# A change to a kernel

A Trainium2 kernel in Tile for eight cores. Each change is traced through the code before it is run; then its result is given, and at the end why.

## The inputs

From the reference program:

~~~python
kernel_name = 'mk_audio_tower_d1_tok_audfeat512_r4_164f15'
~~~

The reference program's inputs, by name, type and shape, before any split over the cores:

~~~text
x: bfloat16 [64, 512, 128]
L0_tok_W0: bfloat16 [128, 1024]
L0_tok_b0: bfloat16 [128]
L0_tok_pos0: bfloat16 [1, 127, 128]
L0_tok_W1: bfloat16 [128, 2048]
L0_tok_b1: bfloat16 [128]
L0_tok_pos1: bfloat16 [1, 63, 128]
L0_tok_W2: bfloat16 [128, 4096]
L0_tok_b2: bfloat16 [128]
L0_tok_pos2: bfloat16 [1, 31, 128]
L0_tok_scale_emb: bfloat16 [3, 128]
L0_attn_W_qkv: bfloat16 [128, 1536]
L0_attn_W_out: bfloat16 [512, 128]
L0_attn_b_out: bfloat16 [128]
L0_ffn_gate_w: bfloat16 [8, 128]
L0_ffn_gate_b: bfloat16 [8]
L0_ffn_sw1: bfloat16 [2, 512, 128]
L0_ffn_sb1: bfloat16 [2, 512]
L0_ffn_sw2: bfloat16 [2, 128, 512]
L0_ffn_sb2: bfloat16 [2, 128]
L0_ffn_rw1: bfloat16 [8, 512, 128]
L0_ffn_rb1: bfloat16 [8, 512]
L0_ffn_rw2: bfloat16 [8, 128, 512]
L0_ffn_rb2: bfloat16 [8, 128]
~~~

## The kernel

This version passes the check below.

~~~python
import numpy as np
import concourse.tile as tile
from concourse import mybir, bass
AX = ("core_a", "core_b", "hbm")
BF = mybir.dt.bfloat16
F32 = mybir.dt.float32
H16 = mybir.dt.float16
ALU = mybir.AluOpType
ACT = mybir.ActivationFunctionType
X = mybir.AxisListType.X
NT = 221
G = 4
GC = 2 * NT
SEG = [(0, 127, 4, 8), (127, 63, 8, 16), (190, 31, 16, 32)]
def input_shard_spec():
    return {"x": (AX, None, None)}
def kernel(tc, ins, outs):
    nc = tc.nc
    out = outs[0]
    PS = bass.MemoryType.PSUM
    from contextlib import ExitStack
    es = ExitStack()
    with es:
        cp = es.enter_context(tc.tile_pool(name="const", bufs=1))
        wk = es.enter_context(tc.tile_pool(name="work", bufs=2))
        zp = es.enter_context(tc.tile_pool(name="zp", bufs=2, space=PS))
        mp = es.enter_context(tc.tile_pool(name="mp", bufs=3, space=PS))
        rp = es.enter_context(tc.tile_pool(name="rp", bufs=1, space=PS))
        ident = nc.inline_tensor(np.eye(128, dtype=np.float32), name="ident_np")
        idb = cp.tile([128, 128], BF, name="idb")
        nc.gpsimd.dma_start(idb[:], ident[:])
        idh = cp.tile([128, 128], H16, name="idh")
        nc.vector.tensor_copy(idh[:], idb[:])
        k8 = np.arange(1, 9, dtype=np.float32)
        invk_np = nc.inline_tensor(np.tile(1.0 / k8, (128, 4)).astype(np.float32), name="invk_np")
        invk = cp.tile([128, 32], F32, name="invk")
        nc.gpsimd.dma_start(invk[:], invk_np[:])
        rst_np = nc.inline_tensor(np.tile((np.arange(8) != 0).astype(np.float32), (128, 4)), name="rst_np")
        rst = cp.tile([128, 32], F32, name="rst")
        nc.gpsimd.dma_start(rst[:], rst_np[:])
        def const(name, arr, dt):
            t = cp.tile(list(arr.shape), dt, name=name)
            src = nc.inline_tensor(np.ascontiguousarray(arr.astype(np.float32)), name=name + "_np")
            nc.gpsimd.dma_start(t[:], src[:])
            return t
        r128 = np.arange(128)
        tri = const("tri", r128[:, None] < r128[None, :], H16)
        iota16 = const("iota16", np.tile(np.arange(1, 17), (128, 1)), F32)
        hmask = const("hmask", -1.0 * ((r128[:, None] // 16) == (np.arange(512)[None, :] // 64)).reshape(128, 4, 128), F32)
        k16 = np.arange(16)
        invk16 = const("invk16", np.tile(1.0 / (k16 + 1), (128, 1)), F32)
        rst16 = const("rst16", np.tile(k16 != 0, (128, 1)), F32)
        ones128 = cp.tile([128, 128], H16, name="ones128")
        nc.vector.memset(ones128[:], 1.0)
        errA = cp.tile([128, 8, 16], F32, name="errA")
        errS = cp.tile([128, 8], F32, name="errS")
        c8b = [cp.tile([128, 2, 8, 8], F32, name=f"c8_{i}") for i in range(2)]
        ntb = [cp.tile([128, 2, 8], F32, name=f"nt_{i}") for i in range(2)]
        Pzb = [cp.tile([128, 2, 4, 64], H16, name=f"Pz_{i}") for i in range(2)]
        for i in range(2):
            nc.gpsimd.memset(c8b[i][:], 0.0)
            nc.gpsimd.memset(ntb[i][:], -1.0)
            nc.gpsimd.memset(Pzb[i][:], 0.0)
        ebase = cp.tile([128, 32], F32, name="ebase")
        nc.gpsimd.memset(ebase[:], float(np.e))
        mhalf = cp.tile([128, 4], F32, name="mhalf")
        nc.vector.memset(mhalf[:], -0.5)
        ones1 = cp.tile([1, 128], BF, name="ones1")
        nc.vector.memset(ones1[:], 1.0)
        xT = cp.tile([128, 1, 4096], BF, name="xT")
        WT = [cp.tile([128, 8 * 2 ** i, 128], BF, name=f"WT{i}") for i in range(3)]
        xf = ins["x"].rearrange("b t f -> (b t) f")
        nc.sync.dma_start_transpose(xT[:, :, 0:2048], xf[0:2048, :])
        for i in range(3):
            nc.sync.dma_start_transpose(WT[i][:], ins[f"L0_tok_W{i}"][:, :])
        xv = xT[:].rearrange("p o (b t) -> p (o b) t", t=512)
        posT = cp.tile([128, NT], F32, name="posT")
        for i, (o, n, s, T) in enumerate(SEG):
            pt = wk.tile([128, 128], BF, name="pt")
            nc.scalar.dma_start(pt[:n, :], ins[f"L0_tok_pos{i}"][0, :, :])
            bs = wk.tile([128, 2], BF, name="bs")
            nc.scalar.dma_start(bs[:, 0:1], ins[f"L0_tok_b{i}"][:].rearrange("(d o) -> d o", o=1))
            nc.scalar.dma_start(bs[:, 1:2], ins["L0_tok_scale_emb"][i, :].rearrange("(d o) -> d o", o=1))
            ps = mp.tile([128, 512], BF, name="mm")
            nc.tensor.transpose(ps[:, :n], pt[:n, :], idb[:n, :n])
            bsum = wk.tile([128, 1], F32, name="bsum")
            nc.vector.tensor_tensor(bsum[:], bs[:, 0:1], bs[:, 1:2], op=ALU.add)
            nc.vector.tensor_scalar(posT[:, o:o + n], ps[:, :n], bsum[:], None, op0=ALU.add)
        wqkv = cp.tile([128, 1536], BF, name="wqkv")
        nc.scalar.dma_start(wqkv[:], ins["L0_attn_W_qkv"][:, :])
        wout = cp.tile([128, 4, 128], BF, name="wout")
        nc.scalar.dma_start(wout[:], ins["L0_attn_W_out"].rearrange("(c p) d -> p c d", p=128))
        bout = cp.tile([128, 128], BF, name="bout")
        nc.scalar.dma_start(bout[:], ins["L0_attn_b_out"].rearrange("(o d) -> o d", o=1).to_broadcast([128, 128]))
        hT = cp.tile([128, G, 512], H16, name="hT")
        nc.vector.memset(hT[:, :, GC:], 0.0)
        NA = 4
        Abuf = [cp.tile([128, 8, 256], H16, name=f"A{i}") for i in range(NA)]
        for a in Abuf:
            nc.gpsimd.memset(a[:], 0.0)
        hTok = cp.tile([128, G, 4, 128], H16, name="hTok")
        h2 = cp.tile([128, G, 4, 128], F32, name="h2")
        fin = cp.tile([128, G, 512], BF, name="fin")
        every = cp.tile([128, G, 8, 512], BF, name="every")
        W1T = cp.tile([128, 10, 512], BF, name="W1T")
        W2T = cp.tile([128, 4, 10, 128], BF, name="W2T")
        b1T = cp.tile([128, 40], F32, name="b1T")
        gwT = cp.tile([128, 8], BF, name="gwT")
        gb = cp.tile([128, 8], BF, name="gb")
        sb2 = cp.tile([2, 128], BF, name="sb2")
        ones2 = cp.tile([2, 128], BF, name="ones2")
        rb2 = cp.tile([8, 128], BF, name="rb2")
        def load_ffn():
            nc.sync.dma_start_transpose(W1T[:, 0:2, :].rearrange("p e f -> p (e f)").unsqueeze(1), ins["L0_ffn_sw1"].rearrange("e f d -> (e f) d"))
            nc.sync.dma_start_transpose(W1T[:, 2:10, :].rearrange("p e f -> p (e f)").unsqueeze(1), ins["L0_ffn_rw1"].rearrange("e f d -> (e f) d"))
            nc.sync.dma_start_transpose(W2T[:, :, 0:2, :].rearrange("p c e d -> p c (e d)"), ins["L0_ffn_sw2"].rearrange("e d f -> (e d) f"))
            nc.sync.dma_start_transpose(W2T[:, :, 2:10, :].rearrange("p c e d -> p c (e d)"), ins["L0_ffn_rw2"].rearrange("e d f -> (e d) f"))
            b1n = cp.tile([40, 128], BF, name="b1n")
            nc.scalar.dma_start(b1n[0:8, :], ins["L0_ffn_sb1"].rearrange("e (c p) -> (e c) p", p=128))
            nc.scalar.dma_start(b1n[8:40, :], ins["L0_ffn_rb1"].rearrange("e (c p) -> (e c) p", p=128))
            ps = mp.tile([128, 512], BF, name="mm")
            nc.tensor.transpose(ps[:, :40], b1n[:], idb[:40, :40])
            nc.vector.tensor_copy(b1T[:], ps[:, :40])
            gwn = cp.tile([8, 128], BF, name="gwn")
            nc.scalar.dma_start(gwn[:], ins["L0_ffn_gate_w"][:, :])
            ps = mp.tile([128, 512], BF, name="mm")
            nc.tensor.transpose(ps[:, :8], gwn[:], idb[:8, :8])
            nc.vector.tensor_copy(gwT[:], ps[:, :8])
            nc.scalar.dma_start(gb[:], ins["L0_ffn_gate_b"].rearrange("(o d) -> o d", o=1).to_broadcast([128, 8]))
            nc.scalar.dma_start(sb2[:], ins["L0_ffn_sb2"][:, :])
            nc.vector.memset(ones2[:], 1.0)
            nc.scalar.dma_start(rb2[:], ins["L0_ffn_rb2"][:, :])
        def embed(H):
            for i, (o, n, s, T) in enumerate(SEG):
                ps = mp.tile([128, 512], F32, name="mm")
                for t in range(T):
                    nc.tensor.matmul(ps[:, :4 * n].rearrange("p (b n) -> p b n", b=4), WT[i][:, t, :],
                                     xv[:, 4 * H:4 * H + 4, t:t + s * (n - 1) + 1:s], start=t == 0, stop=t == T - 1)
                for g in range(2):
                    ov = hT[:, 2 * H + g, :GC].rearrange("p (b n) -> p b n", b=2)[:, :, o:o + n]
                    iv = ps[:, 2 * g * n:2 * (g + 1) * n].rearrange("p (b n) -> p b n", b=2)
                    pv = posT[:, o:o + n].unsqueeze(1).to_broadcast([128, 2, n])
                    nc.vector.tensor_tensor(ov, iv, pv, op=ALU.add)
                yield
        def layernorm(src, dst, tag):
            st = wk.tile([128, 4, 6], F32, name="st" + tag)
            mv = wk.tile([128, 4, 2], F32, name="mv" + tag)
            for c in range(4):
                nc.vector.bn_stats(st[:, c, :], src[:, c, :])
            for c in range(4):
                nc.vector.bn_aggr(mv[:, c, :], st[:, c, :])
            rs = wk.tile([128, 4], F32, name="rs" + tag)
            nc.gpsimd.tensor_scalar(rs[:], mv[:, :, 1], 1e-5, None, op0=ALU.add)
            nc.gpsimd.tensor_tensor(rs[:], rs[:], mhalf[:], op=ALU.pow)
            yield
            for c in range(4):
                nc.vector.tensor_scalar(dst[:, c, :], src[:, c, :], mv[:, c, 0:1], rs[:, c:c + 1], op0=ALU.subtract, op1=ALU.mult)
        qkv = {}
        OTs = {}
        ATd = {}
        IM = (128, NT - 128)
        xnTs = {}
        def preA(g):
            if g == 0:
                pt = mp.tile([128, 512], H16, name="mm")
                for c in range(4):
                    nc.tensor.transpose(pt[:, c * 128:(c + 1) * 128], hT[:, g, c * 128:(c + 1) * 128], idh[:])
                nc.scalar.copy(hTok[:, g].rearrange("p c d -> p (c d)"), pt[:])
            else:
                nc.sync.dma_start_transpose(hTok[:, g], hT[:, g, :])
            yield
            xn = wk.tile([128, 4, 128], H16, name="xn")
            yield from layernorm(hTok[:, g], xn[:], "1")
            nc.gpsimd.tensor_tensor(h2[:, g], hTok[:, g], bout[:].unsqueeze(1).to_broadcast([128, 4, 128]), op=ALU.add)
            xnT = wk.tile([128, 512], H16, name="xnT")
            xnTs[g] = xnT
            if g == 0:
                pt = mp.tile([128, 512], H16, name="mm")
                for c in range(4):
                    nc.tensor.transpose(pt[:, c * 128:(c + 1) * 128], xn[:, c, :], idh[:])
                    nc.scalar.copy(xnT[:, c * 128:(c + 1) * 128], pt[:, c * 128:(c + 1) * 128])
            else:
                for c in range(4):
                    nc.sync.dma_start_transpose(xnT[:, c * 128:(c + 1) * 128].unsqueeze(1), xn[:, c, :])
            yield
        def preB(g):
            xnT = xnTs[g]
            qk = wk.tile([128, 8, GC], H16, name="qk")
            v = wk.tile([128, 2, 2, 512], H16, name="v")
            qkv[g] = (qk, v)
            for c in (0, 4, 1, 5, 2, 6, 3, 7):
                ps = mp.tile([128, 512], F32, name="mm")
                nc.tensor.matmul(ps[:, :GC], wqkv[:, c * 128:(c + 1) * 128], xnT[:, :GC], start=True, stop=True)
                nc.scalar.activation(qk[:, c, :], ps[:, :GC], ACT.Copy, scale=0.125 if c < 4 else 1.0)
                if c in (5, 7):
                    yield
            for b in range(2):
                for jc in range(2):
                    jn = IM[jc]
                    ps = mp.tile([128, 512], F32, name="mm")
                    nc.tensor.matmul(ps[:jn, :], xnT[:, b * NT + jc * 128:b * NT + jc * 128 + jn], wqkv[:, 1024:1536], start=True, stop=True)
                    nc.scalar.activation(v[:jn, b, jc, :], ps[:jn, :], ACT.Copy)
                yield
        def s1(B):
            g, b = divmod(B, 2)
            qk, v = qkv[g]
            A2 = [Abuf[(2 * B + it) % NA] for it in range(2)]
            c8 = c8b[B % 2]
            nt = ntb[B % 2]
            for it in range(2):
                im = IM[it]
                A = A2[it]
                for quad in range(2):
                    z = zp.tile([128, 2, 512], F32, name="z")
                    for hp in range(2):
                        for par in range(2):
                            c = quad * 2 + hp
                            nc.tensor.matmul(z[:im, par, hp * NT:(hp + 1) * NT],
                                             qk[par * 64:par * 64 + 64, c, b * NT + it * 128:b * NT + it * 128 + im],
                                             qk[par * 64:par * 64 + 64, 4 + c, b * NT:(b + 1) * NT], start=True, stop=True)
                    for hp in range(2):
                        for par in range(2):
                            hh = quad * 4 + hp * 2 + par
                            nc.vector.max(c8[:im, it, hh, :], z[:im, par, hp * NT:(hp + 1) * NT])
                    yield
                    q4 = slice(quad * 4, quad * 4 + 4)
                    cs = wk.tile([128, 4, 8], F32, name="cs")
                    csf = cs[:im].rearrange("p a b -> p (a b)")
                    nc.vector.tensor_tensor_scan(csf, rst[:im], c8[:im, it, q4, :].rearrange("p a b -> p (a b)"), 0.0, op0=ALU.mult, op1=ALU.add)
                    nc.vector.scalar_tensor_tensor(csf, csf, -1.0, invk[:im], op0=ALU.add, op1=ALU.mult)
                    nc.vector.tensor_reduce(nt[:im, it, q4], cs[:im], axis=X, op=ALU.max, negate=True)
                    for hp in range(2):
                        for par in range(2):
                            hh = quad * 4 + hp * 2 + par
                            nc.scalar.activation(A[:im, hh, :NT], z[:im, par, hp * NT:(hp + 1) * NT], ACT.Relu, bias=nt[:im, it, hh:hh + 1])
                    yield
                AT = wk.tile([128, 16, 128], H16, name="AT", bufs=4)
                ir = 128 if it == 0 else 96
                nc.sync.dma_start_transpose(AT[:, :, :ir], A[:ir].rearrange("p h j -> p (h j)"))
                ATd.setdefault(B, []).append(AT)
        def s2(B):
            g, b = divmod(B, 2)
            qk, v = qkv[g]
            A2 = [Abuf[(2 * B + it) % NA] for it in range(2)]
            c8 = c8b[B % 2]
            nt = ntb[B % 2]
            Pz = Pzb[B % 2]
            fl = wk.tile([128, 2, 8], H16, name="fl")
            nc.vector.scalar_tensor_tensor(fl[:], c8[:, :, :, 7], -1.0, nt[:], op0=ALU.mult, op1=ALU.is_lt)
            pr_ = mp.tile([128, 512], F32, name="mm")
            nc.tensor.matmul(pr_[:, 0:8], tri[:], fl[:, 0, :], start=True, stop=True)
            nc.tensor.matmul(pr_[:, 8:16], tri[:], fl[:, 1, :], start=True, stop=False)
            nc.tensor.matmul(pr_[:, 8:16], ones128[:], fl[:, 0, :], start=False, stop=True)
            sid = errA[:, B]
            nc.vector.scalar_tensor_tensor(sid, pr_[:, 0:16], 1.0, fl[:].rearrange("p a b -> p (a b)"), op0=ALU.add, op1=ALU.mult)
            diag = Pz[:].rearrange("p i b x -> p (i b) x")
            dg = bass.AP(diag.tensor, diag.offset, [diag.ap[0], [64, 8], [48, 2], [1, 16]])
            Pc = wk.tile([128, 16, 16], H16, name="Pc")
            nc.vector.tensor_tensor(Pc[:], iota16[:].unsqueeze(1).to_broadcast([128, 16, 16]), sid.unsqueeze(2).to_broadcast([128, 16, 16]), op=ALU.is_equal)
            nc.gpsimd.tensor_copy(dg, Pc[:].rearrange("p (a b) x -> p a b x", b=2))
            yield
            R = rp.tile([128, 512], F32, name="R")
            for it in range(2):
                for par in range(2):
                    for blk in range(4):
                        nc.tensor.matmul(R[blk * 32:blk * 32 + 32, :NT], Pz[:IM[it], it, blk, par * 32:par * 32 + 32], A2[it][:IM[it], blk * 2 + par, :NT],
                                         start=(it == 0 and par == 0), stop=(it == 1 and par == 1), skip_group_check=True, tile_position=(0, blk * 32))
            pT = mp.tile([128, 512], H16, name="mm")
            for it in range(2):
                nc.tensor.transpose(pT[:, it * 128:(it + 1) * 128], Pc[:, it * 8:(it + 1) * 8, :].rearrange("p h x -> p (h x)"), idh[:])
            PT = wk.tile([128, 256], H16, name="PT")
            nc.scalar.copy(PT[:], pT[:, :256])
            yield
            c16 = wk.tile([128, 16], F32, name="c16")
            z2 = wk.tile([128, NT], F32, name="z2")
            nc.vector.max(c16[:, 0:8], R[:, :NT])
            nc.vector.match_replace(z2[:], c16[:, 0:8], R[:, :NT], -1e30)
            nc.vector.max(c16[:, 8:16], z2[:])
            cs2 = wk.tile([128, 16], F32, name="cs2")
            nc.vector.tensor_tensor_scan(cs2[:], rst16[:], c16[:], 0.0, op0=ALU.mult, op1=ALU.add)
            nc.vector.scalar_tensor_tensor(cs2[:], cs2[:], -1.0, invk16[:], op0=ALU.add, op1=ALU.mult)
            delta = wk.tile([128, 1], F32, name="delta")
            nc.vector.tensor_reduce(delta[:], cs2[:], axis=X, op=ALU.max)
            nc.vector.tensor_scalar(delta[:], delta[:], 0.0, None, op0=ALU.max)
            nc.gpsimd.tensor_tensor(errS[:, B:B + 1], c16[:, 15:16], delta[:], op=ALU.subtract)
            Rm = wk.tile([128, 256], H16, name="Rm")
            nc.vector.tensor_scalar(Rm[:, :NT], R[:, :NT], delta[:], None, op0=ALU.min)
            yield
            pR = mp.tile([128, 512], H16, name="mm")
            for jc in range(2):
                nc.tensor.transpose(pR[:IM[jc], jc * 128:(jc + 1) * 128], Rm[:, jc * 128:jc * 128 + IM[jc]], idh[:])
            RT = wk.tile([128, 256], H16, name="RT")
            nc.scalar.copy(RT[:, :128], pR[:, :128])
            nc.scalar.copy(RT[:IM[1], 128:], pR[:IM[1], 128:256])
            yield
            pO = mp.tile([128, 512], F32, name="mm")
            for jc in range(2):
                for blk in range(4):
                    nc.tensor.matmul(pO[blk * 32:blk * 32 + 32, :128], RT[:IM[jc], jc * 128 + blk * 32:jc * 128 + blk * 32 + 32], v[:IM[jc], b, jc, blk * 128:(blk + 1) * 128],
                                     start=jc == 0, stop=jc == 1, skip_group_check=True, tile_position=(0, blk * 32))
            Ou = wk.tile([128, 128], F32, name="Ou")
            nc.scalar.copy(Ou[:], pO[:, :128])
            yield
            Oc = wk.tile([128, 4, 128], H16, name="Oc")
            nc.gpsimd.tensor_tensor(Oc[:], Ou[:].unsqueeze(1).to_broadcast([128, 4, 128]), hmask[:], op=ALU.mult)
            yield
            ATs = ATd[B]
            if b == 0:
                OTs[g] = wk.tile([128, 4, GC], H16, name="OT")
            OT = OTs[g]
            for p2 in range(2):
                ps = mp.tile([128, 512], F32, name="mm")
                for pp in range(2):
                    pr = p2 * 2 + pp
                    nc.tensor.matmul(ps[:, pp * NT:(pp + 1) * NT], Oc[:, pr, :], PT[:, :NT], start=True, stop=False, skip_group_check=True)
                    for it in range(2):
                        im = IM[it]
                        for jc in range(2):
                            jn = IM[jc]
                            for par in range(2):
                                h = pr * 2 + par
                                nc.tensor.matmul(ps[par * 64:par * 64 + 64, pp * NT + it * 128:pp * NT + it * 128 + im],
                                                 v[:jn, b, jc, h * 64:(h + 1) * 64], ATs[it][:jn, h * 2 + jc, :im],
                                                 start=False, stop=jc == 1, skip_group_check=True)
                nc.vector.tensor_copy(OT[:, p2 * 2:p2 * 2 + 2, b * NT:(b + 1) * NT], ps[:, :2 * NT].rearrange("p (a n) -> p a n", a=2))
                yield
            if b == 1:
                ps = mp.tile([128, 512], F32, name="mm")
                for c in range(4):
                    cm = 128 if c < 3 else GC - 384
                    for k in range(4):
                        nc.tensor.matmul(ps[:cm, c * 128:(c + 1) * 128], OT[:, k, c * 128:c * 128 + cm], wout[:, k, :], start=k == 0, stop=k == 3)
                nc.vector.tensor_tensor(h2[:, g, 0:3], ps[:, :384].rearrange("p (c d) -> p c d", d=128), h2[:, g, 0:3], op=ALU.add)
                nc.vector.tensor_tensor(h2[:58, g, 3], ps[:58, 384:], h2[:58, g, 3], op=ALU.add)
                yield
        def ffn(g):
            xn = wk.tile([128, 4, 128], H16, name="xn2")
            yield from layernorm(h2[:, g], xn[:], "2")
            yield
            pt = mp.tile([128, 512], H16, name="mm")
            for c in range(4):
                nc.tensor.transpose(pt[:, c * 128:(c + 1) * 128], xn[:, c, :], idh[:])
            xT2 = wk.tile([128, 512], H16, name="xT2")
            nc.vector.tensor_copy(xT2[:], pt[:])
            yield
            pg = mp.tile([128, 512], F32, name="mm")
            for c in range(4):
                nc.tensor.matmul(pg[:, c * 8:(c + 1) * 8], xT2[:, c * 128:(c + 1) * 128], gwT[:], start=True, stop=True)
            lg = wk.tile([128, 4, 8], F32, name="lg")
            nc.vector.tensor_tensor(lg[:], pg[:, :32].rearrange("p (c e) -> p c e", e=8), gb[:].unsqueeze(1).to_broadcast([128, 4, 8]), op=ALU.add)
            m8 = wk.tile([128, 4, 8], F32, name="m8")
            for c in range(4):
                nc.vector.max(m8[:, c, :], lg[:, c, :])
            ex = wk.tile([128, 4, 8], F32, name="ex")
            nc.vector.tensor_tensor(ex[:], lg[:], m8[:, :, 0:1].to_broadcast([128, 4, 8]), op=ALU.subtract)
            nc.scalar.activation(ex[:], ex[:], ACT.Tanh, scale=0.5)
            yield
            den = wk.tile([128, 4, 8], F32, name="den")
            nc.vector.tensor_scalar(den[:], ex[:], -1.0, 1.0, op0=ALU.mult, op1=ALU.add)
            nc.vector.reciprocal(den[:], den[:])
            nc.vector.scalar_tensor_tensor(ex[:], ex[:], 1.0, den[:], op0=ALU.add, op1=ALU.mult)
            sm = wk.tile([128, 4], F32, name="sm")
            nc.vector.tensor_reduce(sm[:], ex[:], axis=X, op=ALU.add)
            nc.vector.reciprocal(sm[:], sm[:])
            mk = wk.tile([128, 4, 8], F32, name="mk")
            nc.vector.tensor_tensor(mk[:], lg[:], m8[:, :, 1:2].to_broadcast([128, 4, 8]), op=ALU.is_ge)
            nc.vector.tensor_tensor(ex[:], ex[:], mk[:], op=ALU.mult)
            cwt = wk.tile([128, 4, 8], F32, name="cwt")
            nc.vector.tensor_tensor(cwt[:], ex[:], sm[:].unsqueeze(2).to_broadcast([128, 4, 8]), op=ALU.mult)
            cwb = wk.tile([128, 4, 8], BF, name="cwb")
            nc.vector.tensor_copy(cwb[:], cwt[:])
            yield
            pcw = mp.tile([128, 512], BF, name="mm")
            for c in range(4):
                nc.tensor.transpose(pcw[:8, c * 128:(c + 1) * 128], cwb[:, c, :], idb[:])
            cwT = wk.tile([8, 512], BF, name="cwT")
            nc.vector.tensor_copy(cwT[:], pcw[:8, :])
            yield
            acc = wk.tile([128, 4, 128], F32, name="acc")
            hrs = {}
            for e in range(10):
                hr = wk.tile([128, 4, GC], H16, name="hr", bufs=3)
                for c in range(4):
                    ps = mp.tile([128, 512], F32, name="mm")
                    nc.tensor.matmul(ps[:, :GC], W1T[:, e, c * 128:(c + 1) * 128], xT2[:, :GC], start=True, stop=True)
                    nc.scalar.activation(hr[:, c, :], ps[:, :GC], ACT.Gelu, bias=b1T[:, e * 4 + c:e * 4 + c + 1])
                hrs[e] = hr
                yield
                if e == 0:
                    continue
                ps = mp.tile([128, 512], F32, name="mm")
                for c in range(4):
                    cm = 128 if c < 3 else GC - 384
                    es_ = [0, 1] if e == 1 else [e]
                    first = True
                    if e == 1:
                        nc.tensor.matmul(ps[:cm, c * 128:(c + 1) * 128], ones2[:, :cm], sb2[:], start=True, stop=False)
                        nc.tensor.matmul(ps[:cm, c * 128:(c + 1) * 128], cwT[:, c * 128:c * 128 + cm], rb2[:], start=False, stop=False)
                        first = False
                    for ee in es_:
                        for k in range(4):
                            nc.tensor.matmul(ps[:cm, c * 128:(c + 1) * 128], hrs[ee][:, k, c * 128:c * 128 + cm], W2T[:, k, ee, :], start=first, stop=(ee == es_[-1] and k == 3))
                            first = False
                if e == 1:
                    nc.vector.tensor_tensor(acc[:, 0:3], ps[:, :384].rearrange("p (c d) -> p c d", d=128), h2[:, g, 0:3], op=ALU.add)
                    nc.vector.tensor_tensor(acc[:58, 3], ps[:58, 384:], h2[:58, g, 3], op=ALU.add)
                else:
                    for c in range(4):
                        cm = 128 if c < 3 else GC - 384
                        dst = acc[:cm, c, :] if e < 9 else fin[:cm, g, c * 128:(c + 1) * 128]
                        nc.vector.scalar_tensor_tensor(dst, ps[:cm, c * 128:(c + 1) * 128], cwt[:cm, c, e - 2:e - 1], acc[:cm, c, :], op0=ALU.mult, op1=ALU.add)
        nc.gpsimd.memset(fin[:, :, 384:], 0.0)
        def run(*gens):
            gens = [list_steps(x) for x in gens]
            pos = [0.0] * len(gens)
            live = [True] * len(gens)
            while any(live):
                k = min((i for i in range(len(gens)) if live[i]), key=lambda i: pos[i])
                try:
                    next(gens[k][0])
                    pos[k] += 1.0 / gens[k][1]
                except StopIteration:
                    live[k] = False
        def list_steps(x):
            return x
        def take(it, n):
            for _ in range(n):
                try:
                    yield next(it)
                except StopIteration:
                    return
        NH = 6
        run((embed(0), 3))
        run((preA(0), 3))
        nc.sync.dma_start_transpose(xT[:, :, 2048:], xf[2048:, :])
        run((preB(0), 4))
        load_ffn()
        F = {}
        body = []
        for k in range(10):
            jobs = []
            if k < 8:
                jobs.append((s1(k), 8))
            if 1 <= k < 9:
                jobs.append((s2(k - 1), 10 + (k % 2 == 0)))
            if k == 0:
                def both():
                    yield from preA(1)
                    yield from embed(1)
                jobs.append((both(), 6))
            if k % 2 == 0 and 2 <= k <= 4:
                jobs.append((preA((k + 2) // 2), 3))
            if k % 2 == 1 and k < 7:
                jobs.append((preB((k + 1) // 2), 4))
            if k % 2 == 1 and k >= 3:
                f = (k - 3) // 2
                F[f] = ffn(f)
                jobs.append((take(F[f], NH), NH))
            f = (k - 4) // 2
            if k >= 4:
                jobs.append((take(F[f], 5 + k % 2), 5 + k % 2))
            run(*jobs)
        for f in F.values():
            run((f, 11))
        ov = out.rearrange("(r b) t d -> r (b t) d", r=8)
        for g in range(G):
            with tc.collective(replica_groups=[list(range(8))], shared_outs=[every[:, g]], sems=1) as cc:
                inc = cc.remote_dma_broadcast_einops(every[:, g], fin[:, g], remote_sem=cc.sems[0], repeat="R p f -> S p R f")
                cc.wait_inc(cc.sems[0], inc, acquire=[every[:, g]])
            for c in range(4):
                cm = 128 if c < 3 else GC - 384
                r0 = g * GC + c * 128
                eng = nc.sync if c % 2 == 0 else nc.scalar
                eng.dma_start(ov[:, r0:r0 + cm, :].rearrange("r p d -> p r d"), every[:cm, g, :, c * 128:(c + 1) * 128])
~~~

## The check

Each version is built for the chip and then run in the instruction-level simulator with its race detector on. The run must end, and the outputs must be finite and agree with the reference within bounds. A version can fail by a data race, a semaphore race, a deadlock, NaN or inf, wrong values, a read of memory that it has not written, or a refusal by the build. The simulator fills memory that was never written with NaN and refuses most reads of bytes that still belong to an earlier tile. Tile gives a tile its slot at its first write; tiles of one tag take their slots in the order in which the code first writes them, while other ready work may be reordered; a deadlock over slots is found when the kernel is built. The race detector takes semaphore waits and drains, with what follows from them, as order. Queue order serves between TensorE's matmuls and transposes, except in the row-tile case below; on another engine it does not order a compute instruction's write after an earlier compute instruction's read, whatever the distance. It also counts as data races, when nothing orders them, two engines on one PSUM bank and 32-partition quadrant, reads included; two matmuls from different row tiles of one tiling mode into one bank and quadrant; and two Pool instructions in which different Q7 cores both read or both write the same 16 partitions, the cores being counted from each operand's start partition. A wait on an engine's compute instruction covers its earlier compute instructions. Most reads of SBUF or PSUM bytes last written under another tensor's name are refused, padding included.

## Change 1, to the kernel above

~~~diff
--- before.py
+++ after.py
@@ -188,56 +188,69 @@
             qk = wk.tile([128, 8, GC], H16, name="qk")
             v = wk.tile([128, 2, 2, 512], H16, name="v")
             qkv[g] = (qk, v)
-            for c in (0, 4, 1, 5, 2, 6, 3, 7):
-                ps = mp.tile([128, 512], F32, name="mm")
-                nc.tensor.matmul(ps[:, :GC], wqkv[:, c * 128:(c + 1) * 128], xnT[:, :GC], start=True, stop=True)
-                nc.scalar.activation(qk[:, c, :], ps[:, :GC], ACT.Copy, scale=0.125 if c < 4 else 1.0)
-                if c in (5, 7):
-                    yield
-            for b in range(2):
-                for jc in range(2):
-                    jn = IM[jc]
+            work = [("q", c, 0) for c in (0, 4, 1, 5, 2, 6, 3, 7)] + [("v", b, jc) for b in range(2) for jc in range(2)]
+            for i in range(0, 12, 2):
+                pss = []
+                for kind, c, jc in work[i:i + 2]:
                     ps = mp.tile([128, 512], F32, name="mm")
-                    nc.tensor.matmul(ps[:jn, :], xnT[:, b * NT + jc * 128:b * NT + jc * 128 + jn], wqkv[:, 1024:1536], start=True, stop=True)
-                    nc.scalar.activation(v[:jn, b, jc, :], ps[:jn, :], ACT.Copy)
+                    pss.append(ps)
+                    if kind == "q":
+                        nc.tensor.matmul(ps[:, :GC], wqkv[:, c * 128:(c + 1) * 128], xnT[:, :GC], start=True, stop=True)
+                    else:
+                        nc.tensor.matmul(ps[:IM[jc], :], xnT[:, c * NT + jc * 128:c * NT + jc * 128 + IM[jc]], wqkv[:, 1024:1536], start=True, stop=True)
                 yield
-        def s1(B):
-            g, b = divmod(B, 2)
-            qk, v = qkv[g]
-            A2 = [Abuf[(2 * B + it) % NA] for it in range(2)]
-            c8 = c8b[B % 2]
-            nt = ntb[B % 2]
-            for it in range(2):
+                for ps, (kind, c, jc) in zip(pss, work[i:i + 2]):
+                    if kind == "q":
+                        nc.scalar.activation(qk[:, c, :], ps[:, :GC], ACT.Copy, scale=0.125 if c < 4 else 1.0)
+                    else:
+                        nc.scalar.activation(v[:IM[jc], c, jc, :], ps[:IM[jc], :], ACT.Copy)
+        def s1all():
+            zs = {}
+            def zmm(q):
+                B, r = divmod(q, 4)
+                it, quad = divmod(r, 2)
+                g, b = divmod(B, 2)
+                qk = qkv[g][0]
                 im = IM[it]
-                A = A2[it]
-                for quad in range(2):
-                    z = zp.tile([128, 2, 512], F32, name="z")
-                    for hp in range(2):
-                        for par in range(2):
-                            c = quad * 2 + hp
-                            nc.tensor.matmul(z[:im, par, hp * NT:(hp + 1) * NT],
-                                             qk[par * 64:par * 64 + 64, c, b * NT + it * 128:b * NT + it * 128 + im],
-                                             qk[par * 64:par * 64 + 64, 4 + c, b * NT:(b + 1) * NT], start=True, stop=True)
-                    for hp in range(2):
-                        for par in range(2):
-                            hh = quad * 4 + hp * 2 + par
-                            nc.vector.max(c8[:im, it, hh, :], z[:im, par, hp * NT:(hp + 1) * NT])
-                    yield
-                    q4 = slice(quad * 4, quad * 4 + 4)
-                    cs = wk.tile([128, 4, 8], F32, name="cs")
-                    csf = cs[:im].rearrange("p a b -> p (a b)")
-                    nc.vector.tensor_tensor_scan(csf, rst[:im], c8[:im, it, q4, :].rearrange("p a b -> p (a b)"), 0.0, op0=ALU.mult, op1=ALU.add)
-                    nc.vector.scalar_tensor_tensor(csf, csf, -1.0, invk[:im], op0=ALU.add, op1=ALU.mult)
-                    nc.vector.tensor_reduce(nt[:im, it, q4], cs[:im], axis=X, op=ALU.max, negate=True)
-                    for hp in range(2):
-                        for par in range(2):
-                            hh = quad * 4 + hp * 2 + par
-                            nc.scalar.activation(A[:im, hh, :NT], z[:im, par, hp * NT:(hp + 1) * NT], ACT.Relu, bias=nt[:im, it, hh:hh + 1])
-                    yield
-                AT = wk.tile([128, 16, 128], H16, name="AT", bufs=4)
-                ir = 128 if it == 0 else 96
-                nc.sync.dma_start_transpose(AT[:, :, :ir], A[:ir].rearrange("p h j -> p (h j)"))
-                ATd.setdefault(B, []).append(AT)
+                z = zp.tile([128, 2, 512], F32, name="z")
+                zs[q] = z
+                for hp in range(2):
+                    for par in range(2):
+                        c = quad * 2 + hp
+                        nc.tensor.matmul(z[:im, par, hp * NT:(hp + 1) * NT],
+                                         qk[par * 64:par * 64 + 64, c, b * NT + it * 128:b * NT + it * 128 + im],
+                                         qk[par * 64:par * 64 + 64, 4 + c, b * NT:(b + 1) * NT], start=True, stop=True)
+            zmm(0)
+            for q in range(32):
+                B, r = divmod(q, 4)
+                it, quad = divmod(r, 2)
+                im = IM[it]
+                A = Abuf[(2 * B + it) % NA]
+                c8 = c8b[B % 2]
+                nt = ntb[B % 2]
+                z = zs.pop(q)
+                if q < 31:
+                    zmm(q + 1)
+                for hp in range(2):
+                    for par in range(2):
+                        nc.vector.max(c8[:im, it, quad * 4 + hp * 2 + par, :], z[:im, par, hp * NT:(hp + 1) * NT])
+                q4 = slice(quad * 4, quad * 4 + 4)
+                cs = wk.tile([128, 4, 8], F32, name="cs")
+                csf = cs[:im].rearrange("p a b -> p (a b)")
+                nc.vector.tensor_tensor_scan(csf, rst[:im], c8[:im, it, q4, :].rearrange("p a b -> p (a b)"), 0.0, op0=ALU.mult, op1=ALU.add)
+                nc.vector.scalar_tensor_tensor(csf, csf, -1.0, invk[:im], op0=ALU.add, op1=ALU.mult)
+                nc.vector.tensor_reduce(nt[:im, it, q4], cs[:im], axis=X, op=ALU.max, negate=True)
+                yield
+                for hp in range(2):
+                    for par in range(2):
+                        hh = quad * 4 + hp * 2 + par
+                        nc.scalar.activation(A[:im, hh, :NT], z[:im, par, hp * NT:(hp + 1) * NT], ACT.Relu, bias=nt[:im, it, hh:hh + 1])
+                if quad == 1:
+                    AT = wk.tile([128, 16, 128], H16, name="AT", bufs=4)
+                    ir = 128 if it == 0 else 96
+                    nc.sync.dma_start_transpose(AT[:, :, :ir], A[:ir].rearrange("p h j -> p (h j)"))
+                    ATd.setdefault(B, []).append(AT)
+                yield
         def s2(B):
             g, b = divmod(B, 2)
             qk, v = qkv[g]
@@ -247,10 +260,11 @@
             Pz = Pzb[B % 2]
             fl = wk.tile([128, 2, 8], H16, name="fl")
             nc.vector.scalar_tensor_tensor(fl[:], c8[:, :, :, 7], -1.0, nt[:], op0=ALU.mult, op1=ALU.is_lt)
-            pr_ = mp.tile([128, 512], F32, name="mm")
+            pr_ = rp.tile([128, 512], F32, name="r")
             nc.tensor.matmul(pr_[:, 0:8], tri[:], fl[:, 0, :], start=True, stop=True)
             nc.tensor.matmul(pr_[:, 8:16], tri[:], fl[:, 1, :], start=True, stop=False)
             nc.tensor.matmul(pr_[:, 8:16], ones128[:], fl[:, 0, :], start=False, stop=True)
+            yield
             sid = errA[:, B]
             nc.vector.scalar_tensor_tensor(sid, pr_[:, 0:16], 1.0, fl[:].rearrange("p a b -> p (a b)"), op0=ALU.add, op1=ALU.mult)
             diag = Pz[:].rearrange("p i b x -> p (i b) x")
@@ -259,23 +273,25 @@
             nc.vector.tensor_tensor(Pc[:], iota16[:].unsqueeze(1).to_broadcast([128, 16, 16]), sid.unsqueeze(2).to_broadcast([128, 16, 16]), op=ALU.is_equal)
             nc.gpsimd.tensor_copy(dg, Pc[:].rearrange("p (a b) x -> p a b x", b=2))
             yield
-            R = rp.tile([128, 512], F32, name="R")
+            pT = rp.tile([128, 512], H16, name="r")
+            for it in range(2):
+                nc.tensor.transpose(pT[:, it * 128:(it + 1) * 128], Pc[:, it * 8:(it + 1) * 8, :].rearrange("p h x -> p (h x)"), idh[:])
+            yield
+            PT = wk.tile([128, 256], H16, name="PT")
+            nc.scalar.copy(PT[:], pT[:, :256])
+            R = rp.tile([128, 512], F32, name="r")
             for it in range(2):
                 for par in range(2):
                     for blk in range(4):
                         nc.tensor.matmul(R[blk * 32:blk * 32 + 32, :NT], Pz[:IM[it], it, blk, par * 32:par * 32 + 32], A2[it][:IM[it], blk * 2 + par, :NT],
                                          start=(it == 0 and par == 0), stop=(it == 1 and par == 1), skip_group_check=True, tile_position=(0, blk * 32))
-            pT = mp.tile([128, 512], H16, name="mm")
-            for it in range(2):
-                nc.tensor.transpose(pT[:, it * 128:(it + 1) * 128], Pc[:, it * 8:(it + 1) * 8, :].rearrange("p h x -> p (h x)"), idh[:])
-            PT = wk.tile([128, 256], H16, name="PT")
-            nc.scalar.copy(PT[:], pT[:, :256])
             yield
             c16 = wk.tile([128, 16], F32, name="c16")
             z2 = wk.tile([128, NT], F32, name="z2")
             nc.vector.max(c16[:, 0:8], R[:, :NT])
             nc.vector.match_replace(z2[:], c16[:, 0:8], R[:, :NT], -1e30)
             nc.vector.max(c16[:, 8:16], z2[:])
+            yield
             cs2 = wk.tile([128, 16], F32, name="cs2")
             nc.vector.tensor_tensor_scan(cs2[:], rst16[:], c16[:], 0.0, op0=ALU.mult, op1=ALU.add)
             nc.vector.scalar_tensor_tensor(cs2[:], cs2[:], -1.0, invk16[:], op0=ALU.add, op1=ALU.mult)
@@ -286,21 +302,22 @@
             Rm = wk.tile([128, 256], H16, name="Rm")
             nc.vector.tensor_scalar(Rm[:, :NT], R[:, :NT], delta[:], None, op0=ALU.min)
             yield
-            pR = mp.tile([128, 512], H16, name="mm")
+            pR = rp.tile([128, 512], H16, name="r")
             for jc in range(2):
                 nc.tensor.transpose(pR[:IM[jc], jc * 128:(jc + 1) * 128], Rm[:, jc * 128:jc * 128 + IM[jc]], idh[:])
+            yield
             RT = wk.tile([128, 256], H16, name="RT")
             nc.scalar.copy(RT[:, :128], pR[:, :128])
             nc.scalar.copy(RT[:IM[1], 128:], pR[:IM[1], 128:256])
             yield
-            pO = mp.tile([128, 512], F32, name="mm")
+            pO = rp.tile([128, 512], F32, name="r")
             for jc in range(2):
                 for blk in range(4):
                     nc.tensor.matmul(pO[blk * 32:blk * 32 + 32, :128], RT[:IM[jc], jc * 128 + blk * 32:jc * 128 + blk * 32 + 32], v[:IM[jc], b, jc, blk * 128:(blk + 1) * 128],
                                      start=jc == 0, stop=jc == 1, skip_group_check=True, tile_position=(0, blk * 32))
+            yield
             Ou = wk.tile([128, 128], F32, name="Ou")
             nc.scalar.copy(Ou[:], pO[:, :128])
-            yield
             Oc = wk.tile([128, 4, 128], H16, name="Oc")
             nc.gpsimd.tensor_tensor(Oc[:], Ou[:].unsqueeze(1).to_broadcast([128, 4, 128]), hmask[:], op=ALU.mult)
             yield
@@ -309,7 +326,7 @@
                 OTs[g] = wk.tile([128, 4, GC], H16, name="OT")
             OT = OTs[g]
             for p2 in range(2):
-                ps = mp.tile([128, 512], F32, name="mm")
+                ps = rp.tile([128, 512], F32, name="r")
                 for pp in range(2):
                     pr = p2 * 2 + pp
                     nc.tensor.matmul(ps[:, pp * NT:(pp + 1) * NT], Oc[:, pr, :], PT[:, :NT], start=True, stop=False, skip_group_check=True)
@@ -322,30 +339,33 @@
                                 nc.tensor.matmul(ps[par * 64:par * 64 + 64, pp * NT + it * 128:pp * NT + it * 128 + im],
                                                  v[:jn, b, jc, h * 64:(h + 1) * 64], ATs[it][:jn, h * 2 + jc, :im],
                                                  start=False, stop=jc == 1, skip_group_check=True)
+                yield
                 nc.vector.tensor_copy(OT[:, p2 * 2:p2 * 2 + 2, b * NT:(b + 1) * NT], ps[:, :2 * NT].rearrange("p (a n) -> p a n", a=2))
-                yield
             if b == 1:
-                ps = mp.tile([128, 512], F32, name="mm")
+                ps = rp.tile([128, 512], F32, name="r")
                 for c in range(4):
                     cm = 128 if c < 3 else GC - 384
                     for k in range(4):
                         nc.tensor.matmul(ps[:cm, c * 128:(c + 1) * 128], OT[:, k, c * 128:c * 128 + cm], wout[:, k, :], start=k == 0, stop=k == 3)
+                yield
                 nc.vector.tensor_tensor(h2[:, g, 0:3], ps[:, :384].rearrange("p (c d) -> p c d", d=128), h2[:, g, 0:3], op=ALU.add)
                 nc.vector.tensor_tensor(h2[:58, g, 3], ps[:58, 384:], h2[:58, g, 3], op=ALU.add)
-                yield
-        def ffn(g):
+        heads = {}
+        def head(g):
             xn = wk.tile([128, 4, 128], H16, name="xn2")
             yield from layernorm(h2[:, g], xn[:], "2")
             yield
             pt = mp.tile([128, 512], H16, name="mm")
             for c in range(4):
                 nc.tensor.transpose(pt[:, c * 128:(c + 1) * 128], xn[:, c, :], idh[:])
+            yield
             xT2 = wk.tile([128, 512], H16, name="xT2")
             nc.vector.tensor_copy(xT2[:], pt[:])
             yield
             pg = mp.tile([128, 512], F32, name="mm")
             for c in range(4):
                 nc.tensor.matmul(pg[:, c * 8:(c + 1) * 8], xT2[:, c * 128:(c + 1) * 128], gwT[:], start=True, stop=True)
+            yield
             lg = wk.tile([128, 4, 8], F32, name="lg")
             nc.vector.tensor_tensor(lg[:], pg[:, :32].rearrange("p (c e) -> p c e", e=8), gb[:].unsqueeze(1).to_broadcast([128, 4, 8]), op=ALU.add)
             m8 = wk.tile([128, 4, 8], F32, name="m8")
@@ -373,34 +393,38 @@
             pcw = mp.tile([128, 512], BF, name="mm")
             for c in range(4):
                 nc.tensor.transpose(pcw[:8, c * 128:(c + 1) * 128], cwb[:, c, :], idb[:])
+            yield
             cwT = wk.tile([8, 512], BF, name="cwT")
             nc.vector.tensor_copy(cwT[:], pcw[:8, :])
-            yield
+            heads[g] = (xT2, cwt, cwT)
+            yield
+        def body(g, wide=False):
+            xT2, cwt, cwT = heads[g]
             acc = wk.tile([128, 4, 128], F32, name="acc")
             hrs = {}
-            for e in range(10):
-                hr = wk.tile([128, 4, GC], H16, name="hr", bufs=3)
-                for c in range(4):
+            pend = []
+            def w1(e, half):
+                if half == 0:
+                    hrs[e] = wk.tile([128, 4, GC], H16, name="hr", bufs=3)
+                hr = hrs[e]
+                for c in (2 * half, 2 * half + 1):
                     ps = mp.tile([128, 512], F32, name="mm")
                     nc.tensor.matmul(ps[:, :GC], W1T[:, e, c * 128:(c + 1) * 128], xT2[:, :GC], start=True, stop=True)
                     nc.scalar.activation(hr[:, c, :], ps[:, :GC], ACT.Gelu, bias=b1T[:, e * 4 + c:e * 4 + c + 1])
-                hrs[e] = hr
-                yield
-                if e == 0:
-                    continue
-                ps = mp.tile([128, 512], F32, name="mm")
-                for c in range(4):
+            def w2(ps, es_, cs):
+                for c in cs:
                     cm = 128 if c < 3 else GC - 384
-                    es_ = [0, 1] if e == 1 else [e]
+                    o = ps[:cm, c * 128:(c + 1) * 128]
                     first = True
-                    if e == 1:
-                        nc.tensor.matmul(ps[:cm, c * 128:(c + 1) * 128], ones2[:, :cm], sb2[:], start=True, stop=False)
-                        nc.tensor.matmul(ps[:cm, c * 128:(c + 1) * 128], cwT[:, c * 128:c * 128 + cm], rb2[:], start=False, stop=False)
+                    if es_[0] == 0:
+                        nc.tensor.matmul(o, ones2[:, :cm], sb2[:], start=True, stop=False)
+                        nc.tensor.matmul(o, cwT[:, c * 128:c * 128 + cm], rb2[:], start=False, stop=False)
                         first = False
                     for ee in es_:
                         for k in range(4):
-                            nc.tensor.matmul(ps[:cm, c * 128:(c + 1) * 128], hrs[ee][:, k, c * 128:c * 128 + cm], W2T[:, k, ee, :], start=first, stop=(ee == es_[-1] and k == 3))
+                            nc.tensor.matmul(o, hrs[ee][:, k, c * 128:c * 128 + cm], W2T[:, k, ee, :], start=first, stop=(ee == es_[-1] and k == 3))
                             first = False
+            def comb(ps, e):
                 if e == 1:
                     nc.vector.tensor_tensor(acc[:, 0:3], ps[:, :384].rearrange("p (c d) -> p c d", d=128), h2[:, g, 0:3], op=ALU.add)
                     nc.vector.tensor_tensor(acc[:58, 3], ps[:58, 384:], h2[:58, g, 3], op=ALU.add)
@@ -409,6 +433,19 @@
                         cm = 128 if c < 3 else GC - 384
                         dst = acc[:cm, c, :] if e < 9 else fin[:cm, g, c * 128:(c + 1) * 128]
                         nc.vector.scalar_tensor_tensor(dst, ps[:cm, c * 128:(c + 1) * 128], cwt[:cm, c, e - 2:e - 1], acc[:cm, c, :], op0=ALU.mult, op1=ALU.add)
+            for e in range(11):
+                ps = None
+                if e >= 2:
+                    ps = (rp if wide else mp).tile([128, 512], F32, name="r" if wide else "mm")
+                es_ = [0, 1] if e == 2 else [e - 1]
+                for half in range(2):
+                    if e < 10:
+                        w1(e, half)
+                    if e >= 2:
+                        w2(ps, es_, (2 * half, 2 * half + 1))
+                    yield
+                if e >= 2:
+                    comb(ps, e - 1)
         nc.gpsimd.memset(fin[:, :, 384:], 0.0)
         def run(*gens):
             gens = [list_steps(x) for x in gens]
@@ -429,39 +466,38 @@
                     yield next(it)
                 except StopIteration:
                     return
-        NH = 6
         run((embed(0), 3))
         run((preA(0), 3))
         nc.sync.dma_start_transpose(xT[:, :, 2048:], xf[2048:, :])
-        run((preB(0), 4))
+        run((preB(0), 7))
         load_ffn()
-        F = {}
-        body = []
-        for k in range(10):
-            jobs = []
-            if k < 8:
-                jobs.append((s1(k), 8))
-            if 1 <= k < 9:
-                jobs.append((s2(k - 1), 10 + (k % 2 == 0)))
-            if k == 0:
-                def both():
-                    yield from preA(1)
-                    yield from embed(1)
-                jobs.append((both(), 6))
-            if k % 2 == 0 and 2 <= k <= 4:
-                jobs.append((preA((k + 2) // 2), 3))
-            if k % 2 == 1 and k < 7:
-                jobs.append((preB((k + 1) // 2), 4))
-            if k % 2 == 1 and k >= 3:
-                f = (k - 3) // 2
-                F[f] = ffn(f)
-                jobs.append((take(F[f], NH), NH))
-            f = (k - 4) // 2
-            if k >= 4:
-                jobs.append((take(F[f], 5 + k % 2), 5 + k % 2))
-            run(*jobs)
-        for f in F.values():
-            run((f, 11))
+        def both():
+            yield from preA(1)
+            yield from embed(1)
+        with tc.manual_schedule(engines={mybir.EngineType.PE, mybir.EngineType.DVE, mybir.EngineType.Activation}):
+            S1 = s1all()
+            F = {}
+            for k in range(10):
+                jobs = []
+                if k < 8:
+                    jobs.append((take(S1, 8), 8))
+                if 1 <= k < 9:
+                    jobs.append((s2(k - 1), 14 + (k % 2 == 0)))
+                if k == 0:
+                    jobs.append((both(), 6))
+                if k % 2 == 0 and 2 <= k <= 4:
+                    jobs.append((preA((k + 2) // 2), 3))
+                if k % 2 == 1 and k < 7:
+                    jobs.append((preB((k + 1) // 2), 9))
+                if k % 2 == 1 and k >= 3:
+                    jobs.append((head((k - 3) // 2), 9))
+                if k >= 4:
+                    f = (k - 4) // 2
+                    if f not in F:
+                        F[f] = body(f)
+                    jobs.append((take(F[f], 11 + k % 2), 11 + k % 2))
+                run(*jobs)
+            run((body(3, True), 22))
         ov = out.rearrange("(r b) t d -> r (b t) d", r=8)
         for g in range(G):
             with tc.collective(replica_groups=[list(range(8))], shared_outs=[every[:, g]], sems=1) as cc:
~~~

### Trace

**1. Hunks in order.**
- `preB`: twelve jobs in pairs. Two "mm" PSUM tiles are written, then a `yield`, then the ScalarE evacuations.
- `s1` becomes `s1all`: `z` (zp, 2 tiles of 2 banks) is written one quad ahead. `c8b`, `ntb`, `Abuf` and `AT` are reused.
- `s2`: all its PSUM tiles move from "mm" and "R" to `rp` tag "r" (1 bank), with more yields.
- `ffn` is split into `head` (one "mm" held over a yield) and `body` (W2 lags W1 by one expert; its accumulation tile is held over yields).
- Driver: `tc.manual_schedule` over PE, DVE and Activation, with new job weights. `body(3, True)` runs last on "r".

**2. PSUM space.** zp is 2 × 2 = 4 banks, mp is 3, rp is 1, which makes 8 banks of 2 KiB. It fits exactly. The tag changes from "R" to "r" with no tile left on "R".

**3. Does the single "r" slot block inside `s2`?** The order is `pr_` written, yield, `sid` read, then `pT` written. Next `nc.scalar.copy(PT[:], pT[:, :256])` stands before the first R matmul. R's last reader is the `Rm` tensor_scalar, before `pR`. The RT copies precede `pO`, and the `Ou` copy precedes the p2 tiles. The OT copy for p2=0 precedes the p2=1 matmuls. Each slot request follows the previous tile's last reader in code order, and only one `s2` runs at a time. This closes.

**4. z look-ahead.** At q=0, z0 is written by `zmm(0)` and z1 by `zmm(1)`. At q=1, `zmm(2)` needs z0's slot; z0's Relu reads were issued in the second step of q=0. The middle and last trips are alike, and q=31 skips `zmm`. No cycle.

**5. Does `zmm(8)` find `qkv[1]`?** S1 takes 8 steps per k, which is 4 quads. `zmm(8)` comes at q=7, the 7th step in k=1, at position 6/8 = 0.75. `preB(1)` has weight 9; its seven steps start at 0 to 6/9 = 0.667, so all of them are traced earlier. The qk chunks are written under the right name. `zmm(16)` and `zmm(24)` have the same positions against `preB(2)` and `preB(3)`. Good.

**6. AT and hr.** AT has 4 slots: 2 for B and 2 for B−1, while B−2 was consumed in the previous k. hr has 3 slots: at e=2, hr0, hr1 and hr2 are live. `w1(3,0)` comes after `w2` has read hr0 and hr1 in both halves. Both close.

**7. What does "mm" (3 slots) hold across yields?**
- `preB`: `pss` holds 2 tiles at each yield. A step evacuates two, then writes two more.
- `head`: `pt`, `pg` or `pcw`, one at a time.
- `body` for e ≥ 2: `ps` is first written by `w2` in half 0 and read by `comb` after half 1, so 1 tile is held over the middle yield and the next.
- `body` `w1`: each tile is written and read by Gelu at once, but it needs a free slot at that point.

**8. k=1 and k=3.** At k=1 `preB(1)` holds 2 and nothing else uses "mm". At k=3 `preB(2)` holds 2 and `head(0)` at most 1, which is 3 in all. A `preB` step reads its old pair before requesting another, and `head` reads each tile before the next. This fits with no slot spare.

**9. k=4.** `preA(3)` takes the DMA branch and uses no "mm". `body(0)` gets `take(F[f], 11 + k % 2)`, which is 11 steps: e=0 to 4 take 10, and the 11th is e=5 half 0. There `w1(5,0)` comes first. Then `w2(ps, [4], (0,1))` first writes the accumulation tile P. The generator stops at that yield. P is live, and its reader `comb(ps, 4)` has not been issued.

**10. k=5, first round.** The jobs are S1, `s2(4)`, `preB(3)`, `head(1)`, `body(0)`. All positions are 0, and `min` takes them in list order.
- `preB(3)` step 1 writes tiles Q0 and Q1 (chunks 0 and 4) and yields. "mm" now holds P, Q0 and Q1: 3 of 3.
- `head(1)` step 1 is the front of the layernorm, with no PSUM.
- `body(0)` step 12 is e=5 half 1: `w1(5,1)` requests a fourth tile T for c=2. Its matmul is followed by `nc.scalar.activation(hr[:, c, :], ps[:, :GC], ACT.Gelu, ...)`.

**11. Can any of the three be released before T's first write?**
- Q0 and Q1 are read by ScalarE activations in `preB(3)` step 2, traced after T's Gelu. With Activation in manual order, those wait behind that Gelu, which waits for T's matmul.
- P is released by `comb` on DVE. It needs `w2(ps, [4], (2,3))`, which is on PE after T's matmul.

So T's matmul waits for a slot. Each possible release waits for T's matmul, through the Activation order or the PE order. This is a cycle.

**12. Could reordering save it?** With a free scheduler, the two `preB` copies could pass T's Gelu, since nothing in the data ties them. The change names PE, DVE and Activation in `manual_schedule`, whose evident meaning is to keep code order on them. Its implementation is not printed. The Trainium skill (PSUM — Partial Sum Buffer) limits the store to 8 banks per partition, and step 2 uses all eight, so no spare bank exists.

**13. Remaining places.** `body(3, True)` uses "r" for accumulation and "mm" only for `w1`; `comb` precedes the next "r" write, so it is fine. For `body(1)` at k=6 and 7 no `preB` runs. `head(2)` holds 1 and `body` 1, which leaves 1 for `w1`; that is enough. PSUM operands stay on DVE and ScalarE, and GpSimd reads only SBUF (`Ou`, `Pc`). `xT2`, `cwt` and `cwT` have two slots across heads, which suffices.

**14. Weighing.** The cycle at k=5 depends on no timing: three held tiles against three slots, and a fourth whose reader comes before the readers of the others. It should be found when the slots are allotted at the build. No data fault that would be met before it was found. The remaining doubt is whether manual order on Activation is strict. The forecast is a slot deadlock on tag "mm".

Verdict before the run: it deadlocks (chance of passing: 7 in 100).

### Result

The version deadlocked.

~~~text
concourse.bass_interp.DeadlockException: Deadlock detected!
Tile mm_1685 (needed by I-1686, InstMatmult from kernel.py::412) is waiting for a slot of tag 'mm' (without tag= or offset=, a tile's tag is its name) of pool 'mp' (bufs=3); all of that tag's slots are held by mm_1630, mm_1667, mm_1669.
If the tiles on a line above must be live at the same time, raise bufs= for their tag or give some of them another tag.
Core 0, ins I-1687, InstActivation from kernel.py::413 deadlocked waiting for instruction I-1686, InstMatmult from kernel.py::412 to complete in instruction I-1687
Core 0, ins I-1689, InstMatmult from kernel.py::412 deadlocked waiting for instruction I-1686, InstMatmult from kernel.py::412 to start in instruction I-1689
Core 0, ins I-1690, InstActivation from kernel.py::413 deadlocked waiting for instruction I-1689, InstMatmult from kernel.py::412 to complete in instruction I-1690
Core 0, ins I-1690, InstActivation from kernel.py::413 deadlocked waiting for instruction I-1687, InstActivation from kernel.py::413 to start in instruction I-1690
Core 0, ins I-1691, InstMatmult from kernel.py::425 deadlocked waiting for instruction I-1689, InstMatmult from kernel.py::412 to start in instruction I-1691
Core 0, ins I-1692, InstMatmult from kernel.py::425 deadlocked waiting for instruction I-1691, InstMatmult from kernel.py::425 to start in instruction I-1692
Core 0, ins I-1693, InstMatmult from kernel.py::425 deadlocked waiting for instruction I-1692, InstMatmult from kernel.py::425 to start in instruction I-1693
Core 0, ins I-1695, InstMatmult from kernel.py::425 deadlocked waiting for instruction I-1694, InstMatmult 
~~~

## Trying a fix

Steps 10 and 11 found it: mm_1685 is T, wanted by matmul I-1686 and read by I-1687; the holders mm_1630, mm_1667 and mm_1669 are likely P, Q0 and Q1. The repair must leave `preB(3)` no tile over a yield, because `head(1)` also needs one.

~~~diff
--- before.py
+++ after.py
@@ -190,7 +190,8 @@
             qkv[g] = (qk, v)
             work = [("q", c, 0) for c in (0, 4, 1, 5, 2, 6, 3, 7)] + [("v", b, jc) for b in range(2) for jc in range(2)]
-            for i in range(0, 12, 2):
+            width = 2 if g < 3 else 1
+            for i in range(0, 12, width):
                 pss = []
-                for kind, c, jc in work[i:i + 2]:
+                for kind, c, jc in work[i:i + width]:
                     ps = mp.tile([128, 512], F32, name="mm")
                     pss.append(ps)
@@ -199,10 +200,13 @@
                     else:
                         nc.tensor.matmul(ps[:IM[jc], :], xnT[:, c * NT + jc * 128:c * NT + jc * 128 + IM[jc]], wqkv[:, 1024:1536], start=True, stop=True)
-                yield
-                for ps, (kind, c, jc) in zip(pss, work[i:i + 2]):
+                if width == 2:
+                    yield
+                for ps, (kind, c, jc) in zip(pss, work[i:i + width]):
                     if kind == "q":
                         nc.scalar.activation(qk[:, c, :], ps[:, :GC], ACT.Copy, scale=0.125 if c < 4 else 1.0)
                     else:
                         nc.scalar.activation(v[:IM[jc], c, jc, :], ps[:IM[jc], :], ACT.Copy)
+                if width == 1 and i % 2 == 1:
+                    yield
         def s1all():
             zs = {}
~~~

At k=5 `body(0)` holds at most one tile and `head(1)` one, which leaves one of three slots for each tile of `w1` or `preB(3)`, read before the next request. `preB(3)` still yields six times and finishes its chunks before `zmm(24)`. The other passes count at most three, and PSUM stays at 8 banks. The remaining risk is a fault in the manually ordered part that the deadlock hid. Chance of passing: 84 in 100.

The patched version passed the check.

The run confirms that the deadlock is gone and shows no second fault; the patched version was not run on a chip. It cures the fault. It changes `preB(3)` alone, which bears out that the pair of that generator held two of the three slots. It gives up the held pair in `preB(3)` alone, and `preB(0)` to `preB(2)` keep theirs. The cause's "must leave `preB(3)` no tile over a yield" is too strong: it holds only while `body(0)` and `head(1)` keep theirs over the yields. At k=3, `preB(2)` and `head(0)` still fill all three slots.

## Why change 1 failed

A tile waits until one of the `bufs=3` slots of tag "mm" is released, as the message states. Under a fixed engine order, the last reader of some holder must therefore not stand behind the request. Before the change every "mm" tile was read in the step that wrote it, so the tag held nothing over a yield, and there was no manual order.

On a chip. The build stops while the instructions are being ordered, so no program exists and nothing reaches a chip.

The trace in hindsight. The forecast was right, and by the real cause; steps 9 to 11 decided it and hold. Step 12 inferred the strictness of the manual order from its name, since its code is not printed. The message bears that out with a wait for an instruction "to start", I-1690 for I-1687 on Activation. The passes after k=5, which step 13 judged, went through the check in the patched version, as did the full count of three at k=3 in step 8.

To carry over. When tiles are held over yields and engine order is fixed by hand, sum the live tiles of the tag over all interleaved generators, including a generator suspended between rounds. Where the sum fills the slots, check that the last reader of at least one holder does not wait, through engine order or through data, for the instruction that makes the next request.
